# A change to a kernel

A Trainium2 kernel in Tile. Each change is traced through the code before it is run; then its result is given, and at the end why.

## The inputs

From the reference program:

~~~python
kernel_name = 'mk_hybrid_d1_jaxref_r4_5c62de'
~~~

The reference program's inputs, by name, type and shape:

~~~text
L0_attn_a_x: float32 [4, 512, 512]
L0_attn_a_gamma: float32 [512]
L0_attn_a_beta: float32 [512]
L0_attn_a_W1: float32 [128, 512]
L0_attn_a_b1: float32 [128]
L0_attn_a_W2: float32 [64, 128]
L0_attn_a_b2: float32 [64]
L0_attn_a_W3: float32 [1, 64]
L0_attn_a_b3: float32 [1]
L0_attn_a_Wqkv: float32 [192, 512]
L0_attn_a_bqkv: float32 [192]
L0_attn_a_Wout: float32 [512, 64]
L0_attn_a_bout: float32 [512]
L0_attn_b_W_attn: float32 [512, 1536]
L0_attn_b_W_proj: float32 [512, 512]
L0_attn_b_lambda_q1: float32 [512]
L0_attn_b_lambda_k1: float32 [512]
L0_attn_b_lambda_q2: float32 [512]
L0_attn_b_lambda_k2: float32 [512]
L0_ffn_w_gate_up: float32 [4096, 512]
L0_ffn_w_down: float32 [512, 2048]
~~~

## The kernel

This version passes the check below.

~~~python
import heapq
from contextlib import ExitStack
import numpy as np
import concourse.bass as bass
import concourse.tile as tile
from concourse import mybir
from concourse._compat import with_exitstack
from concourse.masks import make_identity
F32 = mybir.dt.float32
F16 = mybir.dt.float16
I32 = mybir.dt.int32
U32 = mybir.dt.uint32
AF = mybir.ActivationFunctionType
ALU = mybir.AluOpType
AX = mybir.AxisListType
PSUM = bass.MemoryType.PSUM
DRAM = bass.MemoryType.DRAM
B, S, D = 4, 512, 512
NT = S // 128
KK = D // 128
INTER = 2048
NC = INTER // 128
TOPK = 51
ROUNDS = (TOPK + 7) // 8
GROUPS = (13, 13, 13, 12)
EPS = 1e-5
ACT_ROWS = ((1,), (), (), ())
R_BUFS = 6
LEAD = 6
SX = 2.0 ** 10
PK_G, PK_B, PK_B1, PK_B2, PK_W3, PK_B3, PK_M1, PK_M2, PK_N = 0, 4, 8, 9, 10, 11, 12, 13, 14
def _size(dt):
    return 2 if dt == F16 else 4
class Plan:
    STICK = 8.0
    DRAIN = 0.1
    PERIOD = 3.41333
    LAG = {"PE": 0.2, "ACT": 0.135, "DVE": 0.12, "POOL": 0.06, "SP": 0.1}
    class Engine:
        def __init__(self, plan, key, eng):
            self.plan, self.key, self.eng = plan, key, eng
        def __getattr__(self, op):
            return lambda *a, **k: self.plan.add(self.key, self.eng, op, a, k)
    def __init__(self, nc):
        self.tasks, self.tiles, self.tags = [], {}, {}
        E = mybir.EngineType
        self.kinds = {"PE": E.PE, "ACT": E.Activation, "DVE": E.DVE, "POOL": E.Pool, "SP": E.SP}
        engs = (("PE", nc.tensor), ("ACT", nc.scalar), ("DVE", nc.vector), ("POOL", nc.gpsimd), ("SP", nc.sync))
        self.engines = [self.Engine(self, k, e) for k, e in engs]
    @staticmethod
    def free(ap):
        n = 1
        for d in list(ap.shape)[1:]:
            n *= d
        return n
    def cost(self, key, op, a, k):
        free = self.free
        if key == "PE":
            n, m = free(a[0]), free(a[1])
            f32 = a[1].dtype == F32
            if op == "transpose":
                return n / 1200 + 0.0025, 128, 0
            w = 32 if m <= 32 else 64 if m <= 64 else 128
            t = (n / 1200 + 0.0027) * 2 if f32 else n / 2400 + 0.0027
            if w < 128:
                t += 0.024 if f32 else 0.012
            return t, w, (a[0].start_partition() or 0) // w if w < 128 else 0
        if key == "SP":
            return 0.48, 0, 0
        aps = [x for x in a if hasattr(x, "tensor")]
        n = max(free(x) for x in aps)
        ptrs = sum(free(x) == 1 for x in list(a[1:]) + list(k.values()) if hasattr(x, "tensor"))
        psum = any(x.space == PSUM for x in aps)
        if key == "ACT":
            if op == "copy":
                t = 0.04 if psum else 0.08 + (0.29 if n > 600 else 0)
            elif "accum_out" in k:
                t = 0.33 if psum or n < 100 else 0.187
            else:
                t = (0.16 if psum else 0.185) + (0.04 if ptrs >= 2 else 0.0 if ptrs else -0.09)
            t += n / 1200
        elif key == "DVE":
            fast = op in ("tensor_scalar", "tensor_copy") and not psum
            if op == "reciprocal":
                t = 0.055 + n * 0.0064
            elif op in ("max_index", "match_replace"):
                t = 0.673
            elif op == "bn_aggr":
                t = 0.095
            elif op == "tensor_reduce" and not psum and list(a[1].ap)[-1][0] != 1:
                t = 0.06 + n * 0.00173
            elif fast and n == 1:
                t = 0.125 if ptrs >= 2 else 0.065
            else:
                t = 0.07 + n / (1920 if fast else 960)
                t += 0.06 * (ptrs if fast else op == "scalar_tensor_tensor" and ptrs > 0)
        elif op == "memset":
            t = 0.07 + n / 1200
        else:
            t = {"indirect_dma_start": 1.25, "affine_select": 0.4, "partition_all_reduce": 0.5, "tensor_tensor": 0.3 + 0.2 * n}[op]
        return t, 0, 0
    @staticmethod
    def span(ap):
        item = _size(ap.dtype)
        dims = list(ap.ap)
        lo = ap.offset
        if ap.space == DRAM:
            return 0, 1, lo * item, (lo + sum(s * (n - 1) for s, n in dims) + 1) * item
        p0 = ap.start_partition()
        lo -= p0 * dims[0][0] if lo >= dims[0][0] and dims[0][0] else 0
        return p0, p0 + ap.shape[0], lo * item, (lo + sum(s * (n - 1) for s, n in dims[1:]) + 1) * item
    def add(self, key, eng, op, a, k):
        i = len(self.tasks)
        deps, tiles = set(), []
        outs = [a[0]] + ([k["accum_out"]] if "accum_out" in k else [])
        ins = [x for x in list(a[1:]) + [v for n, v in k.items() if n != "accum_out"]]
        ins = [x.ap if isinstance(x, bass.IndirectOffsetOnAxis) else x for x in ins]
        for write, group in ((False, ins), (True, outs)):
            for x in group:
                if not hasattr(x, "tensor"):
                    continue
                name = x.tensor.name
                t = self.tiles.get(name)
                if t is None:
                    tag = getattr(x.tensor, "cap_key", None)
                    if tag is not None:
                        bufs = x.tensor.bufs or x.tensor.tag_meta.bufs
                        self.tags.setdefault(tag, [bufs, []])[1].append(name)
                    t = self.tiles[name] = {"tag": tag, "hist": [], "tasks": set()}
                tiles.append(name)
                r = self.span(x)
                keep = []
                for h in t["hist"]:
                    (p0, p1, b0, b1), j, w = h
                    hit = p0 < r[1] and r[0] < p1 and b0 < r[3] and r[2] < b1
                    if hit and (w or write):
                        if j != i:
                            deps.add(j)
                        if write and r[0] <= p0 and p1 <= r[1] and r[2] <= b0 and b1 <= r[3]:
                            continue
                    keep.append(h)
                keep.append((r, i, write))
                t["hist"] = keep
                t["tasks"].add(i)
        cost, width, col = self.cost(key, op, a, k)
        self.tasks.append((key, eng, op, a, k, deps, set(tiles), cost, width, col))
    def run(self, rank, edges, pre, tags, back=False, stick=0.0):
        tasks = self.tasks
        n = len(tasks)
        tags = {k: (b, list(reversed(t))) for k, (b, t) in tags.items()}
        left = {m: len(t["tasks"]) for m, t in self.tiles.items()}
        tagged = {m: t["tag"] for m, t in self.tiles.items()}
        waits = [pre[i] + sum(tagged[m] is not None for m in t[6]) for i, t in enumerate(tasks)]
        ready = [0.0] * n
        start = [0.0] * n
        freed = {m: 0.0 for m in self.tiles}
        now = {k: 0.0 for k in self.kinds}
        queue = 0.0
        able = {k: [] for k in self.kinds if k != "PE"}
        wide = {128: [], 64: [], 32: []}
        soon = {k: [] for k in self.kinds}
        for i in range(n):
            if not waits[i]:
                heapq.heappush(soon[tasks[i][0]], (0.0, i))
        order = []
        mode, cols, alle = 128, {}, 0.0
        win, busy, upto, slow = 0, 0.0, 0.0, False
        P = self.PERIOD
        def settle(i, t):
            if t > ready[i]:
                ready[i] = t
            waits[i] -= 1
            if not waits[i]:
                heapq.heappush(soon[tasks[i][0]], (ready[i], i))
        def place(tag, t):
            if tags[tag][1]:
                for j in self.tiles[tags[tag][1].pop()]["tasks"]:
                    settle(j, t)
        for tag, (bufs, _) in tags.items():
            for _ in range(bufs):
                place(tag, 0.0)
        while len(order) < n:
            best = None
            for k in self.kinds:
                if k == "PE" and (wide[128] or wide[64] or wide[32]) or k != "PE" and able[k]:
                    t = now[k]
                elif soon[k]:
                    t = max(now[k], soon[k][0][0])
                else:
                    continue
                if best is None or t < best[0]:
                    best = (t, k)
            t, k = best
            while soon[k] and soon[k][0][0] <= t:
                i = heapq.heappop(soon[k])[1]
                heapq.heappush(wide[tasks[i][8]] if k == "PE" else able[k], (rank[i], i))
            if k == "PE":
                w = min((h[0][0] - (stick if m == mode else 0.0), m) for m, h in wide.items() if h)[1]
                i = heapq.heappop(wide[w])[1]
                cost, _, col = tasks[i][7:]
                if back:
                    cost *= w / 128
                    end = now[k] = t + cost
                else:
                    if w != mode:
                        t = max(t, alle + self.DRAIN)
                        mode, cols = w, {}
                    t = max(t, cols.get(col, 0.0))
                    while win < int(t / P):
                        slow = busy < 0.58 * P or slow and busy < 0.75 * P
                        win += 1
                        busy = max(0.0, min(upto, (win + 1) * P) - win * P)
                    end = cols[col] = t + cost * (2 if slow else 1)
                    lo, hi = max(t, upto), end + 0.16
                    if hi > upto:
                        busy += max(0.0, min(hi, (win + 1) * P) - lo)
                        upto = hi
                    alle = max(alle, end)
                    now[k] = end if w == 128 else t + 0.0035
            else:
                i = heapq.heappop(able[k])[1]
                end = now[k] = t + tasks[i][7]
                if self.xfer[i] and not back:
                    queue = max(queue, t + 1.35) + self.xfer[i]
                    end = max(queue, t + 1.6 + self.xfer[i])
            order.append(i)
            start[i] = t
            for j, lag in edges[i]:
                settle(j, end + lag)
            for m in tasks[i][6]:
                freed[m] = max(freed[m], end)
                left[m] -= 1
                if not left[m] and tagged[m] is not None:
                    place(tagged[m], freed[m] + 0.2)
        return order, start, max(max(now.values()), alle)
    def issue(self, tc, rounds=5):
        tasks = self.tasks
        n = len(tasks)
        after, before = [[] for _ in range(n)], [[] for _ in range(n)]
        npre, nsuc = [0] * n, [0] * n
        self.xfer = [0.0] * n
        for i, t in enumerate(tasks):
            if t[2] == "dma_start":
                self.xfer[i] = self.free(t[3][0]) * t[3][0].shape[0] * _size(t[3][0].dtype) / 300e3
        for j, t in enumerate(tasks):
            for i in t[5]:
                k, kj = tasks[i][0], t[0]
                lag = 0.0 if k == kj == "PE" else self.LAG[k] + (0.05 if kj in ("PE", "POOL") else 0.0)
                if tasks[i][2] == "indirect_dma_start":
                    lag = 1.5
                after[i].append((j, lag))
                before[j].append((i, lag + (1.6 + self.xfer[i] if self.xfer[i] else 0.0)))
                npre[j] += 1
                nsuc[i] += 1
        rank, t = [], 0.0
        for task in tasks:
            rank.append(t)
            if task[0] == "PE":
                t += task[7] * task[8] / 128
        best = None
        for r in range(rounds + 1):
            key = {m: min(rank[i] for i in t["tasks"]) for m, t in self.tiles.items()}
            tags = {k: (b, sorted(ms, key=key.get) if r else ms) for k, (b, ms) in self.tags.items()}
            order, start, length = self.run(rank, after, npre, tags, stick=self.STICK)
            if best is None or length < best[0]:
                best = (length, order)
            if r == rounds:
                break
            end = [start[i] + tasks[i][7] for i in range(n)]
            key = {m: max(end[i] for i in t["tasks"]) for m, t in self.tiles.items()}
            tags = {k: (b, sorted(ms, key=key.get, reverse=True)) for k, (b, ms) in self.tags.items()}
            _, bs, _ = self.run([-e for e in end], before, nsuc, tags, True)
            rank = [-(bs[i] + tasks[i][7]) for i in range(n)]
        order = best[1]
        with tc.manual_schedule(engines=set(self.kinds.values())):
            for i in order:
                _, eng, op, a, k = tasks[i][:5]
                getattr(eng, op)(*a, **k)
@with_exitstack
def hybrid_block(ctx: ExitStack, tc: tile.TileContext, I, out):
    nc = tc.nc
    plan = Plan(nc)
    T, A, V, P, SP = plan.engines
    ps = ctx.enter_context(tc.tile_pool(name="ps", bufs=3, space=PSUM))
    dram = ctx.enter_context(tc.tile_pool(name="dram", bufs=1, space=DRAM))
    cpool = ctx.enter_context(tc.tile_pool(name="const", bufs=1))
    pp = ctx.enter_context(tc.tile_pool(name="pairs", bufs=2))
    fp = ctx.enter_context(tc.tile_pool(name="ffn", bufs=2))
    def const(name, shape, dt=F32, pool=None):
        return (pool or cpool).tile(shape, dt, name=name, tag=name)
    def zt(name):
        return ps.tile([128, 512], F32, name=name, tag="z", bufs=7)
    def pzt(name):
        return ps.tile([128, 512], F32, name=name, tag="z", bufs=7)
    def simt(name):
        return ps.tile([128, 512], F32, name=name, tag="sim", bufs=1)
    def acct(name):
        return ps.tile([128, 512], F32, name=name, tag="z", bufs=7)
    def wtmp(name):
        return fp.tile([128, 512], F32, name=name, tag="pt", bufs=5)
    def mm(o, l, r, st, sp):
        T.matmul(o, l, r, start=st, stop=sp)
    ident = const("ident", [128, 128])
    make_identity(nc, ident)
    ones = const("ones", [128, 128])
    P.memset(ones, 1.0)
    ebase = const("ebase", [128, 2])
    P.memset(ebase, float(np.float32(np.e)))
    sel = const("sel", [64, NT, 128], F16)
    SP.dma_start(sel, I["sel"])
    pk = const("pk", [128, PK_N])
    SP.dma_start(pk, I["pk"])
    ab1 = const("ab1", [128, 1])
    wout = const("wout", [65, D])
    SP.dma_start(wout, I["wout"])
    w2t = const("w2t", [128, 64])
    SP.dma_start(w2t, I["w2t"])
    xa_d = [dram.tile([128, NT, D], F32, name=f"xa{b}", tag=f"xa{b}") for b in range(B)]
    kv_d = [dram.tile([S, 128], F32, name=f"kv{b}", tag=f"kv{b}") for b in range(B)]
    wf_d = [dram.tile([128, 2, 1536], F16, name=f"wf{c}", tag=f"wf{c}") for c in range(NC)]
    wx_d = [dram.tile([128, 2, 2, 512], F16, name=f"wx{c}", tag=f"wx{c}") for c in range(8)]
    pw = const("pw", [128, 5])
    ipw = const("ipw", [128, 5])
    sc = const("sc", [128, 16])
    s_gu, s_d, s_a, s_p, s_w = (sc[:, i : i + 1] for i in range(5))
    c_tanh, c_down, c_exp, c_proj, c_kv, w_up, w_dn, c_nexp = (sc[:, i : i + 1] for i in range(5, 13))
    w2s = const("w2s", [128, 2, 64], F16)
    w2f = const("w2f", [128, 64])
    def top(dst, src, n):
        w = fp.tile([128, 4, 128], F32, name="diag", tag="ft", bufs=2)
        z = zt("top")
        for i in range(n):
            V.tensor_scalar(w[:, i, :], ident, src[:, i : i + 1], None, ALU.mult)
        mm(z[:, 0 : n * 128], ones, w[:, 0:n, :], True, True)
        V.tensor_reduce(dst, z[:, 0 : n * 128].rearrange("p (a n) -> p a n", n=128), AX.X, ALU.max)
    def pow2(dst, src, n):
        top(dst, src, n)
        d = dst.bitcast(I32)
        V.tensor_scalar(dst, dst, 1e-36, None, ALU.max)
        V.tensor_scalar(d, d, 0x7F800000, 1, ALU.bitwise_and, ALU.logical_shift_right)
        V.tensor_scalar(d, d, 127 << 22, None, ALU.add)
        V.tensor_scalar(d, d, 0x7F800000, None, ALU.bitwise_and)
    def rsqrt(y, x, u):
        yi = y.bitcast(I32)
        V.tensor_scalar(yi, x.bitcast(I32), 1, None, ALU.logical_shift_right)
        V.tensor_scalar(yi, yi, -1, 0x5F3759DF, ALU.mult, ALU.add)
        for _ in range(4):
            V.tensor_tensor(u, y, y, ALU.mult)
            V.scalar_tensor_tensor(u, u, -0.5, x, ALU.mult, ALU.mult)
            V.scalar_tensor_tensor(y, u, 1.5, y, ALU.add, ALU.mult)
    def prep_w2():
        b1 = pk[:, PK_B1 : PK_B1 + 1]
        V.scalar_tensor_tensor(ab1, b1, -1.0, b1, ALU.mult, ALU.max)
        j2 = fp.tile([128, 64], F32, name="j2", tag="ft", bufs=2)
        n1 = const("n1", [128, 1], pool=fp)
        A.activation(j2, w2t, AF.Square, accum_out=n1)
        pow2(pw[:, 4:5], n1, 1)
        V.reciprocal(ipw[:, 4:5], pw[:, 4:5])
        V.tensor_scalar(s_w, ipw[:, 4:5], 2.0 ** 12, None, ALU.mult)
        V.tensor_scalar(w_up, ipw[:, 4:5], 2.0 ** 26, None, ALU.mult)
        V.tensor_scalar(w_dn, pw[:, 4:5], 2.0 ** -26, None, ALU.mult)
        wn = fp.tile([128, 64], F32, name="w2n", tag="ft", bufs=2)
        V.tensor_scalar(wn, w2t, s_w, -1.0, ALU.mult, ALU.mult)
        V.tensor_copy(w2s[:, 0, :], wn)
        V.tensor_tensor(w2s[:, 1, :], wn, w2s[:, 0, :], ALU.subtract)
        V.tensor_scalar(w2f, w2t, s_w, None, ALU.mult)
    def prep_scales():
        n2 = const("n2", [128, 68], pool=fp)
        loads = [I["wgu"][t * 128 : (t + 1) * 128] for t in range(32)]
        loads += [I["wdn"][t * 128 : (t + 1) * 128, q * 512 : (q + 1) * 512] for t in range(4) for q in range(4)]
        loads += [I["wat"][t * 128 : (t + 1) * 128] for t in range(12)]
        loads += [I["wpr"][t * 128 : (t + 1) * 128] for t in range(4)]
        for i, src in enumerate(loads):
            w = wtmp(f"wn{i}")
            SP.dma_start(w, src)
            A.activation(w, w, AF.Square, accum_out=n2[:, i : i + 1])
            yield 0.5
        V.tensor_reduce(n2[:, 64:68], n2[:, 32:48].rearrange("p (t q) -> p t q", q=4), AX.X, ALU.add)
        nm = const("nm4", [128, 4], pool=fp)
        for k, (lo, hi) in enumerate(((0, 32), (64, 68), (48, 60), (60, 64))):
            V.tensor_reduce(nm[:, k : k + 1], n2[:, lo:hi], AX.X, ALU.max)
        pow2(pw[:, 0:4], nm, 4)
        V.reciprocal(ipw[:, 0:4], pw[:, 0:4])
        for k, e in enumerate((9, 12, 9, 12)):
            V.tensor_scalar(sc[:, k : k + 1], ipw[:, k : k + 1], 2.0 ** e, None, ALU.mult)
        p = [pw[:, i : i + 1] for i in range(4)]
        V.tensor_scalar(c_tanh, p[0], 2.0 ** -20, None, ALU.mult)
        V.tensor_scalar(c_down, p[0], p[0], 2.0 ** -16, ALU.mult, ALU.mult)
        V.tensor_scalar(c_down, c_down, p[1], None, ALU.mult)
        V.tensor_scalar(c_proj, p[2], p[3], 2.0 ** -21, ALU.mult, ALU.mult)
        V.tensor_scalar(c_proj, c_proj, 0.8, None, ALU.mult)
    def prep_lambda():
        yield 0
        dt_ = fp.tile([128, 2], F32, name="ldot", tag="ldot", bufs=1)
        for i in range(2):
            lv = [wtmp(f"lam{i}_{j}") for j in range(2)]
            for j in range(2):
                k = 2 * j + i
                SP.dma_start(lv[j], I["lam"][:, k * D : (k + 1) * D].to_broadcast([128, D]))
            V.tensor_tensor(lv[0], lv[0], lv[1], ALU.mult)
            V.tensor_reduce(dt_[:, i : i + 1], lv[0], AX.X, ALU.add)
        ev = fp.tile([128, 2], F32, name="lexp", tag="lexp", bufs=1)
        P.tensor_tensor(ev, ebase, dt_, ALU.pow)
        lm = fp.tile([128, 4], F32, name="lmv", tag="lmv", bufs=1)
        lam, nlam, mx, ic = (lm[:, i : i + 1] for i in range(4))
        V.tensor_tensor(lam, ev[:, 0:1], ev[:, 1:2], ALU.subtract)
        V.tensor_scalar(lam, lam, 0.2, None, ALU.add)
        V.tensor_scalar(nlam, lam, -1.0, None, ALU.mult)
        V.tensor_tensor(mx, lam, nlam, ALU.max)
        V.tensor_scalar(mx, mx, 1.0, None, ALU.max)
        V.tensor_scalar(mx.bitcast(I32), mx.bitcast(I32), 0x7F800000, None, ALU.bitwise_and)
        V.reciprocal(ic, mx)
        V.scalar_tensor_tensor(c_kv, pk[:, PK_M2 : PK_M2 + 1], nlam, pk[:, PK_M1 : PK_M1 + 1], ALU.mult, ALU.add)
        V.tensor_scalar(c_kv, c_kv, ic, 2.0 ** -16, ALU.mult, ALU.mult)
        V.tensor_scalar(c_exp, pw[:, 2:3], pw[:, 2:3], 2.0 ** -11, ALU.mult, ALU.mult)
        V.tensor_scalar(c_exp, c_exp, mx, None, ALU.mult)
        V.tensor_scalar(c_nexp, c_exp, -1.0, None, ALU.mult)
    def split(name, hi, lo, src, s):
        w = fp.tile([128, 512], F32, name=name, tag="pt", bufs=5)
        SP.dma_start(w, src)
        A.activation(hi, w, AF.Copy, scale=s)
        V.scalar_tensor_tensor(lo, w, s, hi, ALU.mult, ALU.subtract)
    def layernorm(name, src, dst, tiles):
        n, t0 = len(tiles), tiles[0]
        st = fp.tile([128, n, 6], F32, name=name + "st", tag="lnst", bufs=2)
        mv = fp.tile([128, n, 2], F32, name=name + "mv", tag="lnmv", bufs=2)
        rs = fp.tile([128, 4, n], F32, name=name + "rs", tag="lnrs", bufs=2)
        for i, t in enumerate(tiles):
            V.bn_stats(st[:, i, :], src[:, t, :])
        for i in range(n):
            V.bn_aggr(mv[:, i, :], st[:, i, :])
        V.tensor_scalar(rs[:, 0, :], mv[:, :, 1], EPS, SX ** -2.0, ALU.add, ALU.mult)
        rsqrt(rs[:, 1, :], rs[:, 0, :], rs[:, 3, :])
        V.scalar_tensor_tensor(rs[:, 2, :], mv[:, :, 0], -1.0, rs[:, 1, :], ALU.mult, ALU.mult)
        for i, t in enumerate(tiles):
            A.activation(dst[:, t, :], src[:, t, :], AF.Identity, scale=rs[:, 1, i : i + 1], bias=rs[:, 2, i : i + 1])
    st_a = {}
    def phase_a(b):
        x = bigt(f"x{b}")
        if b == 0:
            for t in range(NT):
                SP.dma_start(x[:, t], I["x"][b, t * 128 : (t + 1) * 128])
        else:
            SP.dma_start(x, I["x"][b].rearrange("(t p) d -> p t d", p=128))
        wa = bigt(f"wa{b}", (128, 1472))
        SP.dma_start(wa, I["wa"])
        w1t = wa[:, 0:512].rearrange("p (k n) -> p k n", k=KK)
        wqkv = wa[:, 512:1280].rearrange("p (k n) -> p k n", k=KK)
        bqkv = wa[:, 1280:1472]
        xl = bigt(f"xl{b}")
        xa = bigt(f"xs{b}")
        st = fp.tile([128, NT, 6], F32, name=f"ln0_{b}st", tag="lnst", bufs=2)
        mv = fp.tile([128, NT, 2], F32, name=f"ln0_{b}mv", tag="lnmv", bufs=2)
        rs = fp.tile([128, 8, NT], F32, name=f"ln0_{b}rs", tag="lnrs", bufs=2)
        n = 2 if b == 0 else NT
        for t0 in range(0, NT, n):
            ts = range(t0, t0 + n)
            a, c, r1, r, nb, na = (rs[:, i, t0 : t0 + n] for i in range(6))
            for t in ts:
                V.bn_stats(st[:, t, :], x[:, t, :])
                V.bn_aggr(mv[:, t, :], st[:, t, :])
            mean, var = mv[:, t0 : t0 + n, 0], mv[:, t0 : t0 + n, 1]
            V.tensor_scalar(a, var, EPS, None, ALU.add)
            V.scalar_tensor_tensor(c, a, EPS, var, ALU.mult, ALU.add)
            rsqrt(rs[:, 2:4, t0 : t0 + n], rs[:, 0:2, t0 : t0 + n], rs[:, 6:8, t0 : t0 + n])
            V.scalar_tensor_tensor(nb, mean, -1.0, r, ALU.mult, ALU.mult)
            for t in ts:
                if b == 0 and t % 2:
                    V.tensor_scalar(xl[:, t, :], x[:, t, :], mv[:, t, 0:1], rs[:, 3, t : t + 1], ALU.subtract, ALU.mult)
                else:
                    A.activation(xl[:, t, :], x[:, t, :], AF.Identity, scale=rs[:, 3, t : t + 1], bias=rs[:, 4, t : t + 1])
            yield 0
            V.scalar_tensor_tensor(na, mean, -1.0, r1, ALU.mult, ALU.mult)
            V.tensor_scalar(r1, r1, 1.0, None, ALU.add)
            for t in ts:
                V.tensor_scalar(xa[:, t, :], x[:, t, :], rs[:, 2, t : t + 1], rs[:, 5, t : t + 1], ALU.mult, ALU.add)
            yield 0
        SP.dma_start(xa_d[b], xa)
        xn = bigt(f"xnT{b}", (128, KK, S))
        for k in range(KK):
            tp = zt(f"xt{b}_{k}")
            for t in range(NT):
                T.transpose(tp[:, t * 128 : (t + 1) * 128], xl[:, t, k * 128 : (k + 1) * 128], ident)
            gk, bk = pk[:, PK_G + k : PK_G + k + 1], pk[:, PK_B + k : PK_B + k + 1]
            if b == 0 and k % 2:
                V.tensor_scalar(xn[:, k, :], tp, gk, bk, ALU.mult, ALU.add)
            else:
                A.activation(xn[:, k, :], tp, AF.Identity, scale=gk, bias=bk)
            yield 1
        hp = zt(f"hp{b}")
        for k in range(KK):
            mm(hp, w1t[:, k, :], xn[:, k, :], k == 0, k == KK - 1)
        m1 = pp.tile([128, 8], F32, name=f"hm{b}", tag="hm", bufs=3)
        V.tensor_reduce(m1[:, 0:1], hp, AX.X, ALU.max, apply_absolute_value=True)
        V.tensor_tensor(m1[:, 0:1], m1[:, 0:1], ab1, ALU.add)
        top(m1[:, 1:2], m1[:, 0:1], 1)
        V.tensor_scalar(m1[:, 1:2], m1[:, 1:2], 1e-18, None, ALU.max)
        V.tensor_scalar(m1[:, 1:2].bitcast(I32), m1[:, 1:2].bitcast(I32), 0x7F800000, None, ALU.bitwise_and)
        V.reciprocal(m1[:, 2:3], m1[:, 1:2])
        V.tensor_scalar(m1[:, 3:4], m1[:, 2:3], 2.0 ** 14, None, ALU.mult)
        V.tensor_scalar(m1[:, 4:5], m1[:, 2:3], w_up, pk[:, PK_B2 : PK_B2 + 1], ALU.mult, ALU.mult)
        V.tensor_scalar(m1[:, 5:6], m1[:, 1:2], w_dn, pk[:, PK_W3 : PK_W3 + 1], ALU.mult, ALU.mult)
        V.tensor_scalar(m1[:, 6:7], m1[:, 3:4], pk[:, PK_B1 : PK_B1 + 1], None, ALU.mult)
        tr = bigt(f"ht{b}", (128, 2, S))
        hc = pp.tile([128, 2, S], F32, name=f"h32{b}", tag="hw", bufs=4)
        A.activation(hc[:, 0, :], hp, AF.Copy, scale=m1[:, 3:4])
        A.activation(hc[:, 1, :], hp, AF.Identity, scale=m1[:, 3:4], bias=m1[:, 6:7])
        V.tensor_scalar(tr.bitcast(I32), hc.bitcast(I32), -8192, None, ALU.bitwise_and)
        hw = pp.tile([128, 2, S], F32, name=f"hw{b}", tag="hw", bufs=4)
        hv = hw.bitcast(F16).rearrange("p a (n t) -> p a n t", t=2)
        A.copy(hv[:, :, :, 1], tr)
        V.tensor_tensor(hv[:, :, :, 0], hc, tr, ALU.subtract)
        yield 4
        zp = zt(f"zp{b}")
        av = hw[:, 1, :].bitcast(F16).rearrange("p (g s k t) -> p g s k t", s=2, k=16, t=2)
        for n, (w, t) in enumerate(((0, 0), (1, 1), (0, 1))):
            for s in range(2):
                mm(zp[64 * s : 64 * s + 64, 0:256], w2s[:, w, :], av[:, :, s, :, t], n == 0, n == 2)
        zb = pp.tile([128, 256], F32, name=f"zb{b}", tag="zb", bufs=2)
        V.tensor_scalar(zb, zp[:, 0:256], -1.0, m1[:, 4:5], ALU.mult, ALU.add)
        w3 = pp.tile([128, 47], F32, name=f"w3{b}", tag="w3", bufs=3)
        P.memset(w3, 0.0)
        V.tensor_copy(w3[0:64, 15:16], m1[0:64, 5:6])
        V.tensor_copy(w3[64:128, 31:32], m1[64:128, 5:6])
        q = pp.tile([128, NT, 64], F32, name=f"q{b}", tag="q", bufs=3)
        kv = fp.tile([128, NT, 128], F32, name=f"kvs{b}", tag="pt", bufs=5)
        for t in range(NT):
            qp = zt(f"qp{b}_{t}")
            for k in range(KK):
                mm(qp[:, 0:192], xn[:, k, t * 128 : (t + 1) * 128], wqkv[:, k, :], k == 0, k == KK - 1)
            V.tensor_tensor(q[:, t, :], qp[:, 0:64], bqkv[:, 0:64], ALU.add)
            V.tensor_tensor(kv[:, t, :], qp[:, 64:192], bqkv[:, 64:192], ALU.add)
            yield 1
        SP.dma_start(kv_d[b].rearrange("(t p) e -> p t e", p=128), kv)
        st_a[b] = (hw, zb, w3, q, hc, m1)
    sims = {}
    row = [0]
    topks = []
    def pair_group(b, it, k, g):
        hw, zb, _, _, h32, m1 = st_a[b]
        i1 = it * 128 + g * 32 + k
        m = pp.tile([128, 2, S], F32, name=f"m{b}_{i1}", tag="m", bufs=3)
        z = acct(f"z{b}_{i1}") if b == 0 and g % 2 else pzt(f"z{b}_{i1}")
        r = pp.tile([128, S], F32, name=f"r{b}_{i1}", tag="r", bufs=R_BUFS)
        if g in ACT_ROWS[b]:
            for s in range(2):
                i = i1 + 16 * s
                A.activation(m[:, s, :], h32[:, 0, :], AF.Relu, scale=-1.0, bias=h32[:, 1, i : i + 1])
                mm(z[64 * s : 64 * s + 64, :], w2f, m[:, s, :], True, True)
            bias = m1[:, 4:5]
        else:
            V.tensor_scalar(m[:, 0, :], hw[:, 0, :], hw[:, 1, i1 : i1 + 1], None, ALU.min)
            V.tensor_scalar(m[:, 1, :], hw[:, 0, :], hw[:, 1, i1 + 16 : i1 + 17], None, ALU.min)
            mv = m.bitcast(F16).rearrange("p a (n t) -> p a n t", t=2)
            for n, (w, t) in enumerate(((0, 0), (1, 1), (0, 1))):
                for s in range(2):
                    mm(z[64 * s : 64 * s + 64, :], w2s[:, w, :], mv[:, s, :, t], n == 0, n == 2)
            c = it * 64 + g * 16 + k
            bias = zb[:, c : c + 1]
        A.activation(r, z, AF.Relu, bias=bias)
        return r
    sims_open = {}
    def pair_sums(b, it, k, rr):
        w3 = st_a[b][2]
        if k == 0:
            sims_open[0] = simt(f"sim{b}_{it}")
        sim = sims_open[0]
        for g in range(4):
            mm(sim[32 * g : 32 * g + 32, :], w3[:, 15 - k : 47 - k], rr[g], k == 0, k == 15)
        if k < 15:
            return
        s = pp.tile([128, S], F32, name=f"sims{b}_{it}", tag="sims", bufs=2)
        A.activation(s, sim, AF.Identity, bias=pk[:, PK_B3 : PK_B3 + 1])
        dg = s[:, it * 128 : (it + 1) * 128]
        P.affine_select(dg, dg, [[-1, 128]], ALU.not_equal, 0.0, base=0, channel_multiplier=1)
        sims[b, it] = s
        topks.append([topk_tile(b, it), row[0], b])
    aos = {}
    def topk_tile(b, it):
        s = sims.pop((b, it))
        idx = pp.tile([128, 8 * ROUNDS], U32, name=f"idx{b}_{it}", tag="idx")
        vm = pp.tile([128, 8 * ROUNDS], F32, name=f"vm{b}_{it}", tag="vm")
        for r in range(ROUNDS):
            sl = slice(8 * r, 8 * r + 8)
            V.max(vm[:, sl], s)
            V.max_index(idx[:, sl], vm[:, sl], s)
            if r + 1 < ROUNDS:
                V.match_replace(s, vm[:, sl], s, -3.0e38)
            yield 0.7
        q = st_a[b][3][:, it, :]
        sc_ = pp.tile([128, TOPK, 32], F32, name=f"sc{b}_{it}", tag="sc", bufs=1)
        gs = []
        lo = 0
        for gi, n in enumerate(GROUPS):
            g = pp.tile([128, 13, 128], F32, name=f"g{b}_{it}_{gi}", tag="g", bufs=5)
            for j in range(n):
                P.indirect_dma_start(
                    g[:, j, :], None, kv_d[b], bass.IndirectOffsetOnAxis(ap=idx[:, lo + j : lo + j + 1], axis=0))
            V.tensor_tensor(g[:, :n, 0:64], g[:, :n, 0:64], q.unsqueeze(1).to_broadcast([128, n, 64]), ALU.mult)
            V.tensor_tensor(sc_[:, lo : lo + n, :], g[:, :n, 0:32], g[:, :n, 32:64], ALU.add)
            gs.append((g, lo, n))
            lo += n
            yield 3
        mx = pp.tile([128, 2, 32], F32, name=f"mx{b}_{it}", tag="mx")
        c = float(1.0 / np.sqrt(2.0))
        V.tensor_reduce(mx[:, 0, :], sc_.rearrange("p n h -> p h n"), AX.X, ALU.max)
        V.tensor_scalar(mx[:, 0, :], mx[:, 0, :], -c, None, ALU.mult)
        for h in range(32):
            A.activation(sc_[:, :, h], sc_[:, :, h], AF.Exp, scale=c, bias=mx[:, 0, h : h + 1], accum_out=mx[:, 1, h : h + 1])
            if h % 4 == 3:
                yield 1
        V.reciprocal(mx[:, 1, :], mx[:, 1, :])
        pa = pp.tile([128, 4, 64], F32, name=f"pa{b}_{it}", tag="pa", bufs=1)
        for gi, (g, lo, n) in enumerate(gs):
            pv = g[:, :n, 64:128]
            V.tensor_tensor(
                pv.rearrange("p n (d h) -> p n d h", d=2),
                pv.rearrange("p n (d h) -> p n d h", d=2),
                sc_[:, lo : lo + n, :].unsqueeze(2).to_broadcast([128, n, 2, 32]), ALU.mult)
            V.tensor_reduce(pa[:, gi, :], pv.rearrange("p n c -> p c n"), AX.X, ALU.add)
            yield 1
        ao = pp.tile([128, 64], F32, name=f"ao{b}_{it}", tag="ao", bufs=8)
        V.tensor_reduce(ao, pa.rearrange("p g c -> p c g"), AX.X, ALU.add)
        V.tensor_tensor(
            ao.rearrange("p (d h) -> p d h", d=2), ao.rearrange("p (d h) -> p d h", d=2),
            mx[:, 1, :].unsqueeze(1).to_broadcast([128, 2, 32]), ALU.mult)
        aos[b, it] = ao
    def bigt(name, shape=(128, NT, D), dt=F32):
        return fp.tile(list(shape), dt, name=name, tag="big", bufs=5)
    def out_a(b):
        X = fp.tile([128, NT, D], F32, name=f"X{b}", tag="X", bufs=2)
        SP.dma_start(X, xa_d[b])
        for it in range(NT):
            tp = zt(f"aop{b}_{it}")
            T.transpose(tp[0:64, 0:128], aos.pop((b, it)), ident)
            at = fp.tile([65, 128], F32, name=f"at{b}_{it}", tag="hl", bufs=2)
            P.memset(at[64:65, :], 1.0)
            A.copy(at[0:64, :], tp[0:64, 0:128])
            yield 0.4
            op = zt(f"op{b}_{it}")
            mm(op, at, wout, True, True)
            V.tensor_tensor(X[:, it, :], op, X[:, it, :], ALU.add)
            yield 0.9
        return X
    def normed_t(name, X, zt=zt):
        xh = bigt(name + "xh")
        xt = bigt(name + "xt", (128, 2, KK, S), F16)
        for hf in range(2):
            tiles = range(2 * hf, 2 * hf + 2)
            layernorm(f"{name}{hf}", X, xh, tiles)
            yield 5
            for t in tiles:
                tp = zt(f"{name}t{t}")
                for k in range(KK):
                    T.transpose(tp[:, k * 128 : (k + 1) * 128], xh[:, t, k * 128 : (k + 1) * 128], ident)
                tv = tp.rearrange("p (k n) -> p k n", k=KK)
                cs = slice(t * 128, (t + 1) * 128)
                A.copy(xt[:, 0, :, cs], tv)
                V.tensor_tensor(xt[:, 1, :, cs], tv, xt[:, 0, :, cs], ALU.subtract)
                yield 0.5
        return xt
    PARTS = ((0, 0), (0, 1), (1, 0))
    def ffn(name, X, first=False):
        xt = yield from normed_t(name, X)
        H = S // 2
        def down(acc, h, w, c):
            for n, (i, j) in enumerate(PARTS):
                for t in range(2):
                    mm(acc[t], h[:, i, t * 128 : (t + 1) * 128], w[:, j, :], c == 0 and n == 0, c == NC - 1 and n == 2)
                yield 0.43
        def load_wd(nm, c):
            w = fp.tile([128, 2, 512], F16, name=f"{name}{nm}{c}", tag="wd", bufs=3)
            SP.dma_start(w, wf_d[c][:, :, 1024:1536])
            return w
        def add(acc, t0):
            for t in range(2):
                V.scalar_tensor_tensor(X[:, t0 + t, :], acc[t], c_down, X[:, t0 + t, :], ALU.mult, ALU.add)
        hk = fp.tile([128, NC, 2, H], F16, name=f"{name}hk", tag="hk", bufs=1)
        acc = [acct(f"{name}a{t}") for t in range(2)]
        for c in range(NC):
            w = fp.tile([128, 2, 2, KK, 128], F16, name=f"{name}w{c}", tag="wgu", bufs=2)
            wr = w.rearrange("p h g k m -> p h (g k m)")
            if first:
                wd = fp.tile([128, 2, 512], F16, name=f"{name}wd{c}", tag="wd", bufs=3)
                for q in range(3):
                    cs = slice(q * 512, q * 512 + 512)
                    o = wd if q == 2 else wr[:, :, cs]
                    split(f"{name}wr{c}_{q}", o[:, 0], o[:, 1], I["wf"][c, :, cs], s_d if q == 2 else s_gu)
                SP.dma_start(wf_d[c][:, :, 0:1024], wr)
                SP.dma_start(wf_d[c][:, :, 1024:1536], wd)
            else:
                SP.dma_start(wr, wf_d[c][:, :, 0:1024])
                wd = load_wd("wd", c)
            gu = []
            for g in range(2):
                z = zt(f"{name}z{c}_{g}")
                n = 0
                for (i, j) in PARTS:
                    for k in range(KK):
                        mm(z, w[:, i, g, k, :], xt[:, j, k, :], n == 0, n == 11)
                        n += 1
                    yield 0.86
                gu.append(z)
            t = fp.tile([128, S], F32, name=f"{name}t{c}", tag="ft", bufs=2)
            A.activation(t, gu[0], AF.Tanh, scale=c_tanh)
            V.scalar_tensor_tensor(t, t, 1.0, gu[0], ALU.add, ALU.mult)
            V.scalar_tensor_tensor(t, gu[1], 2.0 ** -35, t, ALU.mult, ALU.mult)
            ha = fp.tile([128, 2, H], F16, name=f"{name}h{c}", tag="fh", bufs=3)
            for h, ts_ in ((ha, slice(0, H)), (hk[:, c], slice(H, S))):
                A.copy(h[:, 0, :], t[:, ts_])
                V.tensor_tensor(h[:, 1, :], t[:, ts_], h[:, 0, :], ALU.subtract)
            if c:
                yield from down(acc, *last)
            last = (ha, wd, c)
        yield from down(acc, *last)
        add(acc, 0)
        acc = [acct(f"{name}b{t}") for t in range(2)]
        for c in range(NC):
            yield from down(acc, hk[:, c], load_wd("we", c), c)
        add(acc, 2)
    def serial(*gens):
        for g in gens:
            yield from g()
    def attn_b(name, X, first=False, late=False):
        z_ = pzt if late else zt
        s_cost = 0.8 if late else 1.2
        PT, ppool, ptag = (R_BUFS, pp, "r") if late else (5, fp, "pt")
        xt = yield from normed_t(name, X, z_)
        def load_wx(w, c, s):
            if first:
                for j in range(2):
                    split(f"{name}wr{c}_{j}", w[:, 0, j], w[:, 1, j], I["wx"][:, 2 * c + j, :], s)
                SP.dma_start(wx_d[c], w)
            else:
                SP.dma_start(w, wx_d[c])
        qk_d = []
        for g in range(4):
            w = fp.tile([128, 2, 2, KK, 128], F16, name=f"{name}wq{g}", tag="wgu", bufs=2)
            load_wx(w.rearrange("p h j k m -> p h j (k m)"), g, s_a)
            qk_d.append(dram.tile([2, 2, 128, S], F16, name=f"{name}qkd{g}", tag="qkd", bufs=8))
            for a in range(2):
                z = z_(f"{name}qk{g}_{a}")
                n = 0
                for (i, j) in PARTS:
                    for k in range(KK):
                        mm(z, w[:, i, a, k, :], xt[:, j, k, :], n == 0, n == 11)
                        n += 1
                hl = fp.tile([128, 2, S], F16, name=f"{name}hl{g}_{a}", tag="hl", bufs=2)
                cs = 2.0 ** -13 if a == 0 else c_kv
                A.activation(hl[:, 0, :], z, AF.Copy, scale=cs)
                V.scalar_tensor_tensor(hl[:, 1, :], z, cs, hl[:, 0, :], ALU.mult, ALU.subtract)
                SP.dma_start(qk_d[g][a].rearrange("h p n -> p h n"), hl)
                yield 2.6
        def load2(nm, c, s):
            w = bigt(name + nm, (128, 2, 2, 2, 512), F16)
            for kp in range(2):
                load_wx(w[:, kp], c + kp, s)
            return w
        def rows(z, l, w, t):
            n = 0
            for (i, j) in PARTS:
                for k in range(KK):
                    mm(z, l[:, i, k, t * 128 : (t + 1) * 128], w[:, k // 2, j, k % 2, :], n == 0, n == 11)
                    n += 1
        v = bigt(name + "v", (128, NT, D))
        ws = load2("wv", 4, s_a)
        for t in range(NT):
            z = z_(f"{name}v{t}")
            rows(z, xt, ws, t)
            A.copy(v[:, t, :], z)
            yield 2.6
        def stack(g):
            if late:
                qs = pp.tile([98, 4, S], F16, name=f"{name}qs{g}", tag="m", bufs=3)
                ks = pp.tile([98, 4, S], F16, name=f"{name}ks{g}", tag="hw", bufs=4)
            else:
                qks = bigt(f"{name}qks{g}", (98, 2, 4, S), F16)
                qs, ks = qks[:, 0], qks[:, 1]
            for dst, a, order in ((qs, 0, (0, 0, 1)), (ks, 1, (0, 1, 0))):
                for r, part in enumerate(order):
                    SP.dma_start(dst[32 * r : 32 * r + 32], qk_d[g][a, part].rearrange("(h r) n -> r h n", h=4))
            P.memset(ks[96:98], 2.0 ** 11)
            nm = fp.tile([128, 3, 4, 4], F32, name=f"{name}nm{g}", tag="nm", bufs=2)
            for h in range(4):
                for t in range(NT):
                    z = z_(f"{name}s{g}_{h}_{t}")
                    mm(z, qs[0:96, h, t * 128 : (t + 1) * 128], ks[0:96, h, :], True, True)
                    V.tensor_reduce(nm[:, 0, h, t : t + 1], z, AX.X, ALU.max)
                    if True:
                        V.tensor_scalar(nm[:, 2, h, t : t + 1], nm[:, 0, h, t : t + 1], c_nexp, None, ALU.mult)
                        A.activation(z, z, AF.Exp, scale=c_exp, bias=nm[:, 2, h, t : t + 1], accum_out=nm[:, 1, h, t : t + 1])
                    yield s_cost
            yield 1.5
            n = 32
            ms = fp.tile([128, 2 * n], F32, name=f"{name}ms{g}", tag="ms", bufs=2)
            mh = fp.tile([128, n], F16, name=f"{name}mh{g}", tag="mh", bufs=2)
            nf = nm.rearrange("p a h t -> p (a h t)")
            V.tensor_scalar(nf[:, 0:16], nf[:, 0:16], -(2.0 ** -11), None, ALU.mult)
            V.tensor_scalar(nf[:, 16:32], nf[:, 16:32], 2.0 ** -9, None, ALU.mult)
            V.reciprocal(nf[:, 16:32], nf[:, 16:32])
            V.tensor_copy(mh, nf[:, 0:n])
            V.tensor_copy(ms[:, 0:n], mh)
            V.tensor_tensor(ms[:, n : 2 * n], nf[:, 0:n], mh, ALU.subtract)
            zm = z_(f"{name}mt{g}")
            T.transpose(zm[0 : 2 * n, 0:128], ms, ident)
            mr = fp.tile([2 * n, 128], F16, name=f"{name}mr{g}", tag="mr", bufs=2)
            A.copy(mr, zm[0 : 2 * n, 0:128])
            for part in range(2):
                SP.dma_start(qs[96 + part : 97 + part].rearrange("o h (t n) -> o (h t) n", n=128), mr[n * part : n * part + 16, :])
            stacks.append((qs, ks, mr))
        stacks = []
        pre = serial(*(lambda g=g: stack(g) for g in range(4)))
        for _ in range(4 * LEAD):
            yield next(pre)
        at = bigt(name + "ao", (128, 2, KK, S), F16)
        def products(o, st, pt, l):
            for h in range(4):
                mm(o[32 * h : 32 * h + 32, :], l(h), pt[h], st == 0, st == NT - 1)
            return 0.85
        def finish(st, pt, av, g):
            yield products(av, st, pt, lambda h: v[:, st, (4 * g + h) * 32 : (4 * g + h + 1) * 32])
        for g in range(4):
            qs, ks, mr = stacks[g]
            av = (simt if late else acct)(f"{name}av{g}")
            last = None
            for st in range(NT):
                pt = [ppool.tile([128, S], F32, name=f"{name}pt{g}_{st}_{h}", tag=ptag, bufs=PT) for h in range(4)]
                for h in range(4):
                    z = z_(f"{name}st{g}_{st}_{h}")
                    mm(z, ks[:, h, st * 128 : (st + 1) * 128], qs[:, h, :], True, True)
                    A.activation(pt[h], z, AF.Exp, scale=c_exp)
                    yield s_cost
                    yield next(pre, 0)
                    if last and h == PT - 5:
                        yield from finish(*last)
                last = (st, pt, av, g)
            yield from finish(*last)
            rl = fp.tile([128, S], F32, name=f"{name}rl{g}", tag="ft", bufs=2)
            z = z_(f"{name}rb{g}")
            for t in range(NT):
                mm(z[:, t * 128 : (t + 1) * 128], sel[:, t, :], mr, True, True)
            A.activation(rl, z, AF.Copy, scale=2.0 ** -19)
            V.tensor_tensor(rl, av, rl, ALU.mult)
            A.copy(at[:, 0, g, :], rl)
            V.tensor_tensor(at[:, 1, g, :], rl, at[:, 0, g, :], ALU.subtract)
            yield 0
        ws = load2("wp", 6, s_p)
        for t in range(NT):
            z = z_(f"{name}p{t}")
            rows(z, at, ws, t)
            V.scalar_tensor_tensor(X[:, t, :], z, c_proj, X[:, t, :], ALU.mult, ALU.add)
            yield 2.6
    def weave(*parts):
        at = [p[2] for p in parts]
        live = set(range(len(parts)))
        while live:
            i = min(live, key=lambda j: (at[j], j))
            c = next(parts[i][0], None)
            if c is None:
                live.discard(i)
            else:
                at[i] += c / parts[i][1]
                yield c
    def emit(gen):
        for _ in gen:
            pass
    def step_topks(flush=-1):
        for t in list(topks):
            while t[2] <= flush or t[1] <= row[0]:
                c = next(t[0], None)
                if c is None:
                    topks.remove(t)
                    break
                t[1] += c
    def pairs(b):
        last = None
        for it in range(NT):
            for k in range(16):
                row[0] += 1
                step_topks()
                rr = []
                for g in range(4):
                    rr.append(pair_group(b, it, k, g))
                    yield 0.85 if g in ACT_ROWS[b] else 0.65
                    if g == 0 and last:
                        pair_sums(*last)
                        yield 0.86
                last = (b, it, k, rr)
        pair_sums(*last)
        yield 0.86
        if b == B - 1:
            step_topks(b)
    def store(b):
        SP.dma_start(out[b].rearrange("(t p) d -> p t d", p=128), X.pop(b))
    X = {}
    def start(b):
        step_topks(b)
        X[b] = yield from out_a(b)
    def f1(b, **kw):
        return lambda: ffn(f"f{b}", X[b], **kw)
    def at(b, **kw):
        return lambda: attn_b(f"b{b}", X[b], **kw)
    def f2(b):
        def g():
            yield from ffn(f"e{b}", X[b])
            store(b)
        return g
    prep_w2()
    emit(phase_a(0))
    emit(weave((pairs(0), 1, 0), (serial(lambda: phase_a(1), prep_scales, prep_lambda), 0.3, 0)))
    main = serial(lambda: pairs(1), lambda: pairs(2), lambda: pairs(3))
    side = serial(
        lambda: start(0),
        lambda: weave((f1(0, first=True)(), 1, 0), (phase_a(2), 0.2, 20)),
        at(0, first=True),
        lambda: weave((f2(0)(), 1, 0), (phase_a(3), 0.2, 20)),
        lambda: start(1), f1(1), at(1), f2(1), lambda: start(2), f1(2))
    emit(weave((main, 1, 0), (side, 1.8, 100)))
    emit(start(3))
    emit(weave((at(2, late=True)(), 1, 0), (f1(3)(), 1, 20)))
    emit(weave((serial(at(3, late=True), f2(3)), 1, 0), (f2(2)(), 1, 20)))
    plan.issue(tc)
def _layouts(v):
    f = {k[3:]: np.ascontiguousarray(np.asarray(a)) for k, a in v.items()}
    perm = np.array([2 * h + d for d in range(2) for h in range(32)])
    wqkv = f["attn_a_Wqkv"].reshape(3, 64, D)[:, perm].reshape(192, D)
    bqkv = f["attn_a_bqkv"].reshape(3, 64)[:, perm].reshape(1, 192)
    kt = lambda w: w.T.reshape(KK, 128, -1).transpose(1, 0, 2)
    m1 = np.tile(np.repeat(np.array([1.0, 0.0], np.float32), 16), 4)[:, None]
    pk = np.concatenate(
        [f["attn_a_gamma"].reshape(KK, 128).T, f["attn_a_beta"].reshape(KK, 128).T, f["attn_a_b1"][:, None],
         np.tile(f["attn_a_b2"], 2)[:, None], np.tile(f["attn_a_W3"][0], 2)[:, None],
         np.broadcast_to(f["attn_a_b3"], (128, 1)), m1, 1.0 - m1], axis=1)
    wa = np.concatenate([kt(f["attn_a_W1"]).reshape(128, -1), kt(wqkv).reshape(128, -1), np.broadcast_to(bqkv, (128, 192))], axis=1)
    sel = np.zeros((2, 32, NT, 4, 32), np.float16)
    for h in range(4):
        for t in range(NT):
            sel[:, 16 + 4 * h + t, t, h] = 1.0
    sel = sel.reshape(64, NT, 128)
    wgu, wdn = f["ffn_w_gate_up"], f["ffn_w_down"]
    g = wgu.reshape(2, NC, 128, KK, 128).transpose(1, 4, 0, 3, 2).reshape(NC, 128, 1024)
    d = wdn.T.reshape(NC, 128, D)
    wat, wpr = f["attn_b_W_attn"], f["attn_b_W_proj"]
    c = np.arange(256).reshape(4, 4, 16)
    cols = []
    for t in range(4):
        for o in (0, 256):
            cols.append(np.concatenate([np.concatenate([c[t, h] + o, c[t, h] + o + 512]) for h in range(4)]))
    wx = [wat[:, i].reshape(KK, 128, 128).transpose(1, 0, 2).reshape(128, 512) for i in cols]
    wx += [wat[k * 128 : (k + 1) * 128, 1024:] for k in range(KK)]
    wx += [wpr[k * 128 : (k + 1) * 128] for k in range(KK)]
    lam = np.concatenate([f["attn_b_lambda_" + n] for n in ("q1", "q2", "k1", "k2")])[None]
    r = {
        "x": f["attn_a_x"], "pk": pk, "wa": wa, "sel": sel,
        "wout": np.concatenate([f["attn_a_Wout"][:, perm].T, f["attn_a_bout"][None]]), "w2t": f["attn_a_W2"].T,
        "wgu": wgu, "wdn": wdn, "wat": wat.T, "wpr": wpr, "wf": np.concatenate([g, d], axis=2),
        "wx": np.stack(wx, axis=1), "lam": lam,
    }
    return {k: np.ascontiguousarray(a) for k, a in r.items()}
def kernel(**inputs):
    import concourse.bacc as bacc
    from concourse.bass_utils import run_bass_kernel_spmd
    arrays = _layouts(inputs)
    nc = bacc.Bacc("TRN2", target_bir_lowering=False, num_devices=1)
    I = {k: nc.dram_tensor(k, a.shape, mybir.dt.from_np(a.dtype), kind="ExternalInput").ap() for k, a in arrays.items()}
    out = nc.dram_tensor("out", (B, S, D), F32, kind="ExternalOutput").ap()
    with tile.TileContext(nc, schedule_with_timeline_sim=True) as tc:
        hybrid_block(tc, I, out)
    r = run_bass_kernel_spmd(nc, [arrays], core_ids=[0])
    return r.results[0]["out"]
~~~

## The check

Each version is built for the chip and then run in the instruction-level simulator with its race detector on. The run must end, and the outputs must be finite and agree with the reference within bounds. A version can fail by a data race, a semaphore race, a deadlock, NaN or inf, wrong values, a read of memory that it has not written, or a refusal by the build. The simulator fills memory that was never written with NaN and refuses most reads of bytes that still belong to an earlier tile. Tile gives a tile its slot at its first write; tiles of one tag take their slots in the order in which the code first writes them, while other ready work may be reordered; a deadlock over slots is found when the kernel is built.

## Change 1, to the kernel above

~~~diff
--- before.py
+++ after.py
@@ -23,6 +23,7 @@
 TOPK = 51
 ROUNDS = (TOPK + 7) // 8
 GROUPS = (13, 13, 13, 12)
+PAUSE = 10.0
 EPS = 1e-5
 ACT_ROWS = ((1,), (), (), ())
 R_BUFS = 6
@@ -43,6 +44,8 @@
             return lambda *a, **k: self.plan.add(self.key, self.eng, op, a, k)
     def __init__(self, nc):
         self.tasks, self.tiles, self.tags = [], {}, {}
+        self.behind = None
+        self.pause = {}
         E = mybir.EngineType
         self.kinds = {"PE": E.PE, "ACT": E.Activation, "DVE": E.DVE, "POOL": E.Pool, "SP": E.SP}
         engs = (("PE", nc.tensor), ("ACT", nc.scalar), ("DVE", nc.vector), ("POOL", nc.gpsimd), ("SP", nc.sync))
@@ -142,6 +145,10 @@
                 keep.append((r, i, write))
                 t["hist"] = keep
                 t["tasks"].add(i)
+        if self.behind:
+            deps.add(self.behind[0])
+            self.pause[self.behind[0], i] = self.behind[1]
+            self.behind = None
         cost, width, col = self.cost(key, op, a, k)
         self.tasks.append((key, eng, op, a, k, deps, set(tiles), cost, width, col))
     def run(self, rank, edges, pre, tags, back=False, stick=0.0):
@@ -248,6 +255,7 @@
                 lag = 0.0 if k == kj == "PE" else self.LAG[k] + (0.05 if kj in ("PE", "POOL") else 0.0)
                 if tasks[i][2] == "indirect_dma_start":
                     lag = 1.5
+                lag = self.pause.get((i, j), lag)
                 after[i].append((j, lag))
                 before[j].append((i, lag + (1.6 + self.xfer[i] if self.xfer[i] else 0.0)))
                 npre[j] += 1
@@ -535,6 +543,7 @@
         st_a[b] = (hw, zb, w3, q, hc, m1)
     sims = {}
     row = [0]
+    gathered = []
     topks = []
     def pair_group(b, it, k, g):
         hw, zb, _, _, h32, m1 = st_a[b]
@@ -580,27 +589,31 @@
         s = sims.pop((b, it))
         idx = pp.tile([128, 8 * ROUNDS], U32, name=f"idx{b}_{it}", tag="idx")
         vm = pp.tile([128, 8 * ROUNDS], F32, name=f"vm{b}_{it}", tag="vm")
+        q = st_a[b][3][:, it, :]
+        sc_ = pp.tile([128, TOPK, 32], F32, name=f"sc{b}_{it}", tag="sc", bufs=1)
+        gs = []
         for r in range(ROUNDS):
             sl = slice(8 * r, 8 * r + 8)
             V.max(vm[:, sl], s)
+            plan.behind = (gathered[0], PAUSE) if gathered else None
             V.max_index(idx[:, sl], vm[:, sl], s)
             if r + 1 < ROUNDS:
                 V.match_replace(s, vm[:, sl], s, -3.0e38)
-            yield 0.7
-        q = st_a[b][3][:, it, :]
-        sc_ = pp.tile([128, TOPK, 32], F32, name=f"sc{b}_{it}", tag="sc", bufs=1)
-        gs = []
-        lo = 0
-        for gi, n in enumerate(GROUPS):
-            g = pp.tile([128, 13, 128], F32, name=f"g{b}_{it}_{gi}", tag="g", bufs=5)
-            for j in range(n):
+            done = 0
+            for col in range(8 * r, min(8 * r + 8, TOPK)):
+                if not gs or j == GROUPS[len(gs) - 1]:
+                    g, j = pp.tile([128, 13, 128], F32, name=f"g{b}_{it}_{len(gs)}", tag="g", bufs=5), 0
+                    gs.append((g, col, GROUPS[len(gs)]))
                 P.indirect_dma_start(
-                    g[:, j, :], None, kv_d[b], bass.IndirectOffsetOnAxis(ap=idx[:, lo + j : lo + j + 1], axis=0))
-            V.tensor_tensor(g[:, :n, 0:64], g[:, :n, 0:64], q.unsqueeze(1).to_broadcast([128, n, 64]), ALU.mult)
-            V.tensor_tensor(sc_[:, lo : lo + n, :], g[:, :n, 0:32], g[:, :n, 32:64], ALU.add)
-            gs.append((g, lo, n))
-            lo += n
-            yield 3
+                    g[:, j, :], None, kv_d[b], bass.IndirectOffsetOnAxis(ap=idx[:, col : col + 1], axis=0))
+                j += 1
+                done += j == GROUPS[len(gs) - 1]
+            gathered[:] = [len(plan.tasks) - 1]
+            yield 2
+            if done:
+                g, lo, n = gs[-1 if j == GROUPS[len(gs) - 1] else -2]
+                V.tensor_tensor(g[:, :n, 0:64], g[:, :n, 0:64], q.unsqueeze(1).to_broadcast([128, n, 64]), ALU.mult)
+                V.tensor_tensor(sc_[:, lo : lo + n, :], g[:, :n, 0:32], g[:, :n, 32:64], ALU.add)
         mx = pp.tile([128, 2, 32], F32, name=f"mx{b}_{it}", tag="mx")
         c = float(1.0 / np.sqrt(2.0))
         V.tensor_reduce(mx[:, 0, :], sc_.rearrange("p n h -> p h n"), AX.X, ALU.max)
~~~

### Trace

1. The hunks, in order.
 - `PAUSE = 10.0`: a number of the cost model.
 - `Plan.__init__`: fields `behind` and `pause`.
 - `add`: when `behind` is set, the task being added gets one more dependency and an entry in `pause`.
 - `issue`: the lag for such a pair is read from `pause`.
 - `gathered = []`: a list shared by all top-k tiles.
 - `topk_tile`: `q`, `sc_`, `gs` move before the round loop. The gathers move into the rounds, eight columns of `idx` each, with `g` (tag "g", 5 slots, [128, 13, 128]) opened on demand. The multiply by `q` and the add into `sc_` follow the yield when a group has filled. The yields change from 0.7 and 3 to 2 per round.

2. Is `plan.behind` consumed by the right task? `plan.behind = (gathered[0], PAUSE) if gathered else None` stands directly before `V.max_index(...)`, so the next call of `add` is that max_index, and `add` resets the field to None. No yield stands between. For the first round of the first tile `gathered` is empty and `behind` is None. Closed.

3. Can the added dependency form a cycle? `gathered[:] = [len(plan.tasks) - 1]` stores the index of a gather already added, always lower than that of any later max_index. `deps` therefore points backwards only. The pause alters the modelled time and no semaphore; Tile derives its waits from the real accesses. Closed.

4. Is the early gather ordered after the index it uses? Round r writes `idx[:, 8r:8r+8]` with max_index, and the gathers of that round read columns 8r to 8r+7 of the same tile. `add` records the read through `x.ap` for an `IndirectOffsetOnAxis`, and Tile sees the same access. Round 6 covers `range(48, 51)`, three columns, inside the 56 of `idx`. The read of `idx` is sound.

5. Are all names bound? `j` is first read in `not gs or j == GROUPS[len(gs) - 1]`; with `gs` empty the second half is skipped, then `g, j = pp.tile(...), 0` binds both. `len(gs)` names the tile before the append, and `GROUPS[len(gs)]` in the append uses the same length, so group 0 gets 13. Later reads of `GROUPS[len(gs) - 1]` refer to the open group. Bound everywhere.

6. Do the slots of tag "g" and "sc" admit a wait for ever? A tile starts each 16 rows, and its seven rounds take 14 rows, so the max_index tasks of one tile are all added before those of the next. `g` of a later tile may wait for an earlier tile's value products, and its `sc_` (one slot) for the same. Those earlier products depend on nothing from the later tile. No cycle shows.

7. Which tile does each gather write? The write is `g[:, j, :]`, so the binding of `g` matters, not only that of `gs`. Run for the first tile:
 - Round 0, columns 0 to 7: g0 is opened at column 0, entry (g0, 0, 13); j runs 0 to 7 and ends at 8. `done` is 0. `g` is g0.
 - Round 1, columns 8 to 15: j 8 to 12 fill g0 with columns 8 to 12. At column 12, j becomes 13 and `done` becomes 1. At column 13 the test 13 == 13 opens g1, entry (g1, 13, 13). Columns 13, 14, 15 go to g1 at j = 0, 1, 2; j ends at 3. `g` is g1.

8. What happens after the yield of round 1? `done` is 1, so `g, lo, n = gs[-1 if j == GROUPS[len(gs) - 1] else -2]` runs. There `len(gs)` is 2, GROUPS[1] is 13 and j is 3, so the entry is gs[-2] = (g0, 0, 13). The multiply and add rightly process g0. The assignment also rebinds the local `g` to g0, the very name the next gathers write through. Nothing after it sets `g` back.

9. Round 2, columns 16 to 23: `gs` is not empty and j = 3 is not 13, so no tile is opened. The gathers write `g[:, j, :]` with `g` = g0 at j = 3 to 10. These are g0's already processed rows, so Tile orders the writes after the multiply and add, as ordinary overwrites. `done` is 0, j ends at 11.
 Round 3, columns 24 to 31: columns 24 and 25 go to g0 at j = 11 and 12; j becomes 13, `done` 1. Column 26 opens g2, and columns 26 to 31 go to g2 at j = 0 to 5; j ends at 6. After the yield, gs[-2] is g1, with n = 13.

10. What has written g1 by then? Only columns 13, 14, 15, at rows 0 to 2. The next instruction is `V.tensor_tensor(g[:, :n, 0:64], g[:, :n, 0:64], q..., ALU.mult)` with `g` = g1 and n = 13, so it reads rows 0 to 12. Rows 3 to 12, that is 10 × 128 × 4 = 5120 bytes per partition of the tile (the first 64 of each 128 floats read here), have no writer. Could an earlier writer supply them? g1 of the first top-k tile is the second tile of tag "g", with five slots, so it takes a slot no earlier "g" tile used. The bytes are fresh, filled with NaN by the simulator. The read is certain, not a matter of timing: the binding is fixed by the Python loops.

11. The same mistake recurs, briefly. Round 4 sends columns 32 to 38 to g1 at j = 6 to 12, opens g3 at column 39 and rebinds `g` to g2, whose rows 6 to 12 are then read unwritten. Rounds 5 and 6 send columns 40 to 50 to g2 at j = 1 to 11, while g3 holds only row 0 before its 12 rows are read. Once slots are reused by later tiles, the unwritten rows hold an earlier tile's bytes. The later value products also read `g[:, :n, 64:128]` over these rows, and g0's values have been replaced in rows 3 to 12.

12. Weighing. The model dependency, the index reads and the slots close. The rebinding of `g` in the `done` branch breaks every top-k tile on every schedule. Its first effect is the multiply of g1 reading rows 3 to 12 that nothing wrote. NaN in the scores and wrong values from the overwritten g0 would follow from it, but the read of unwritten bytes comes first. The forecast is a failure by an uninitialised read, with NaN as the nearest other naming.

Verdict before the run: it reads memory that it has not written, or goes out of bounds (chance of passing: 2 in 100).

### Result

The version read memory that it had not written, or went out of bounds.

~~~text
RuntimeError: Attempt to read data for sbuf tensor g0_0_1_419 (id: 223) accessed memory that's partially uninitialized
~~~

## Trying a fix

Steps 8 to 10 hold. The message's tensor `g0_0_1_419` is g1 of the first top-k tile: rows 3 to 12 are unwritten when its multiply runs, because `g, lo, n = gs[...]` took the name that the gathers write through. The finished group needs a name of its own, leaving the open `g` bound.

~~~diff
--- before.py
+++ after.py
@@ -612,7 +612,7 @@
             yield 2
             if done:
-                g, lo, n = gs[-1 if j == GROUPS[len(gs) - 1] else -2]
-                V.tensor_tensor(g[:, :n, 0:64], g[:, :n, 0:64], q.unsqueeze(1).to_broadcast([128, n, 64]), ALU.mult)
-                V.tensor_tensor(sc_[:, lo : lo + n, :], g[:, :n, 0:32], g[:, :n, 32:64], ALU.add)
+                gd, lo, n = gs[-1 if j == GROUPS[len(gs) - 1] else -2]
+                V.tensor_tensor(gd[:, :n, 0:64], gd[:, :n, 0:64], q.unsqueeze(1).to_broadcast([128, n, 64]), ALU.mult)
+                V.tensor_tensor(sc_[:, lo : lo + n, :], gd[:, :n, 0:32], gd[:, :n, 32:64], ALU.add)
         mx = pp.tile([128, 2, 32], F32, name=f"mx{b}_{it}", tag="mx")
         c = float(1.0 / np.sqrt(2.0))
~~~

Groups now fill at columns 12, 25, 38 and 50. The first three select gs[-2], since column 13, 26 or 39 has opened the next tile, and the last selects gs[-1] with n = 12. Every row is gathered before its multiply, and `sc_` is covered from 0 to 50. No tile or slot is added. The remaining risk is a slot deadlock between neighbouring top-k tiles; that the earlier tile's value products depend on nothing from the later tile makes it unlikely. Chance of passing: 88 in 100.

The patched version passed the check.

The patched version passes, so no slot deadlock stopped it when it was built; it was not run on a chip. The patch cures the fault by keeping the open tile's name, adds no ordering, and keeps the early gathers, `gathered` and `PAUSE`, so it gives up nothing of the change. No run tested `PAUSE` or the moved gathers alone. The printed code rebinds `g` to a finished group in one other place, `for gi, (g, lo, n) in enumerate(gs):`, which runs after the tile's last gather and so redirects no write.

## Why change 1 failed

The deciding rule comes from the code: a Python local keeps its last binding across a yield, so a branch that processes a finished group may not leave the name through which later writes go bound to that group. In the original kernel `g` was a fresh tile per group, filled and processed before the next was opened.

A chip would be harmed, as the code shows: rows already multiplied are overwritten before their value halves are used, and other rows are multiplied over stale bytes (not run on a chip).

The trace in hindsight. The forecast before the run was right, and steps 8 to 10 decided it. Step 11's row counts agree with a recount.

The failing run shows that the build finishes, so no cycle over dependencies or slots stopped it, as steps 3 and 6 held. The later effects in step 11 were not run, as the first bad read ends the simulation. In the patched version each column lands in its own group, so they do not arise.

To carry over. When a loop that fills a tile is split across yields and a processing branch is put inside it, check whether the branch rebinds the name that the next writes use, by running the loop past the first group boundary.
